# First-batch score tiles 2 and 3 moved to the row-paired matmul form, with the duplicated q columns they need prepared on GpSimd

A Trainium2 kernel in raw Bass, reviewed for correctness before it was run.

## The reference

~~~python
import numpy as np
import jax
import jax.numpy as jnp
def _softmax(x, axis=-1):
    return jax.nn.softmax(x, axis=axis)
def _gelu(x):
    return jax.nn.gelu(x, approximate=True)
def _silu(x):
    return jax.nn.silu(x)
def _sigmoid(x):
    return jax.nn.sigmoid(x)
def _layernorm(x, axis=-1, eps=1e-05):
    m = jnp.mean(x, axis=axis, keepdims=True)
    v = jnp.var(x, axis=axis, keepdims=True)
    return (x - m) / jnp.sqrt(v + eps)
def _scatter_add(tgt, idx, src, axis=0):
    return tgt.at[idx].add(src)
def _segment_sum(src, seg, n):
    return jax.ops.segment_sum(src, seg, n)
kernel_name = 'mk_xattn_seq_d1_seqx_r2_d3dc25'
def setup_inputs(seed: int=0):
    np.random.seed(seed)
    _w = jnp.asarray
    def _rec_inputs():
        import jax
        import jax.numpy as jnp
        _rk = jax.random.key(seed)
        x = -0.0003929 + 0.9999 * jax.random.normal(jax.random.fold_in(_rk, 1), (8, 512, 1024), jnp.float32)
        _lenS = 512 - jax.random.randint(jax.random.fold_in(_rk, 7), (8,), 0, max(1, 512 // 4) + 1, jnp.int32)
        _lenS2 = 512 - jax.random.randint(jax.random.fold_in(_rk, 8), (8,), 0, max(1, 512 // 4) + 1, jnp.int32)
        _ctx_2048P = jax.random.normal(jax.random.fold_in(_rk, 11), (8, 16, 1024), jnp.float32)
        _ctx_2048c = jax.random.dirichlet(jax.random.fold_in(_rk, 511), 0.3 * jnp.ones((16,), jnp.float32), (8, 512))
        _ctx_2048t = jnp.einsum('bsk,bkd->bsd', _ctx_2048c, _ctx_2048P)
        _ctx_2048t = _ctx_2048t * jax.lax.rsqrt(jnp.mean(jnp.square(_ctx_2048t)) + 1e-12) * 0.953939
        ctx_2048 = 2.81802e-05 + 1.00001 * (_ctx_2048t + 0.3 * jax.random.normal(jax.random.fold_in(_rk, 611), (8, 512, 1024), jnp.float32))
        return (x, ctx_2048)
    x, ctx_2048 = _rec_inputs()
    def _L0_xattn_setup():
        import jax, jax.numpy as jnp
        import numpy as np
        B, C1, C2, N = (8, 512, 512, 1024)
        D = C2 // 8
        key = jax.random.key(seed)
        ks = jax.random.split(key, 8)
        s1 = 1.0 / np.sqrt(C1)
        s2 = 1.0 / np.sqrt(C2)
        return {'x1': jax.random.normal(ks[0], (B, C1, N), jnp.float32), 'x2': jax.random.normal(ks[1], (B, C2, N), jnp.float32), 'Wq': jax.random.uniform(ks[2], (D, C1), jnp.float32, -s1, s1), 'bq': jax.random.uniform(ks[3], (D,), jnp.float32, -s1, s1), 'Wk': jax.random.uniform(ks[4], (D, C2), jnp.float32, -s2, s2), 'bk': jax.random.uniform(ks[5], (D,), jnp.float32, -s2, s2), 'Wv': jax.random.uniform(ks[6], (C1, C2), jnp.float32, -s2, s2), 'bv': jax.random.uniform(ks[7], (C1,), jnp.float32, -s2, s2)}
    _L0_xattn_all = _L0_xattn_setup()
    _L0_xattn_in = {k: v for k, v in _L0_xattn_all.items() if k in ('Wq', 'bq', 'Wk', 'bk', 'Wv', 'bv')}
    del _L0_xattn_all
    return {'x': x, 'ctx_2048': ctx_2048, 'L0_xattn_Wq': _L0_xattn_in['Wq'], 'L0_xattn_bq': _L0_xattn_in['bq'], 'L0_xattn_Wk': _L0_xattn_in['Wk'], 'L0_xattn_bk': _L0_xattn_in['bk'], 'L0_xattn_Wv': _L0_xattn_in['Wv'], 'L0_xattn_bv': _L0_xattn_in['bv']}
def reference(x, ctx_2048, L0_xattn_Wq, L0_xattn_bq, L0_xattn_Wk, L0_xattn_bk, L0_xattn_Wv, L0_xattn_bv):
    import jax
    import jax.numpy as jnp
    def _L0_xattn_ref(x1, x2, Wq, bq, Wk, bk, Wv, bv):
        import jax, jax.numpy as jnp
        import numpy as np
        B, C1, C2, N = (8, 512, 512, 1024)
        D = C2 // 8
        q = jnp.einsum('bcn,dc->bnd', x1, Wq) + bq
        k = jnp.einsum('bcn,dc->bdn', x2, Wk) + bk[:, None]
        v = jnp.einsum('bcn,dc->bdn', x2, Wv) + bv[:, None]
        attn = jax.nn.softmax(jnp.einsum('bnd,bdm->bnm', q, k), axis=2)
        attn_out = jnp.einsum('bcm,bnm->bcn', v, attn)
        return attn_out + x1
    x = _L0_xattn_ref(x, ctx_2048, L0_xattn_Wq, L0_xattn_bq, L0_xattn_Wk, L0_xattn_bk, L0_xattn_Wv, L0_xattn_bv)
    return x
_drawn_inputs = setup_inputs
def setup_inputs(seed=0):
    import zlib
    import numpy as np
    out = dict(_drawn_inputs(seed))
    spreads = {}
    factors = {'L0_xattn_bq': 2.746, 'L0_xattn_bk': 8.0}
    for name, (base, spread) in spreads.items():
        noise = np.random.default_rng([zlib.crc32(name.encode()), seed]).standard_normal(out[name].shape)
        drawn = base * np.exp(spread * noise) if base else spread * noise
        out[name] = jnp.asarray(drawn.astype(out[name].dtype))
    for name, factor in factors.items():
        out[name] = (out[name] * factor).astype(out[name].dtype)
    return out
~~~

## The kernel before

This version passed the check below.

Parts that the change does not touch are left out, as marked.

~~~python
from contextlib import ExitStack
import concourse.bass as bass
from concourse import mybir
F32 = mybir.dt.float32
F32R = mybir.dt.float32r
ACT = mybir.ActivationFunctionType
ALU = mybir.AluOpType
AX_X = mybir.AxisListType.X
B, C, N, D = 8, 512, 1024, 64
P = 128
KT = C // P
CT = C // P
MT = N // P
HALVES = 2
NH = N // HALVES
NT = NH // P
ST = HALVES * NT
OG = HALVES * CT
ACC = MT + OG
BANKS = 4
OUTS = 4
WARM = 4
WARM_COLS = 256
Q = 32
NQ = P // Q
PAIRS = MT // 2
DVE_PAIRS = PAIRS // 2 + PAIRS
MOVED = NQ * NQ * 16
SP_STEPS = (0, 1)
ACT_STEPS = (2, 3)
V_BANK0 = (0, 1, 2, 3, 0, 1, 0, 1)
Q_BANK = 3
OUT_BANK = (2, 3, 0, 1)
V_BANK = (2, 3, 0, 1, 2, 3, 0, 1)
ROW_PARTS = 11
ROW_PART = {"out00": 1, "out02": 2, "q": 3, "out10": 4, "k_low": 5, "k_high": 6, "out12": 7,
            "v0": 8, "v2": 9, "v4": 10, "v6": 11}
LAST_MS = 2
VW = C - D
L_MOVES = 2 * NQ * 16
QH = NH // 2
HEAD = KT * P * N
TAIL = KT * P * NH
WKQ = P * C
def build(nc, x1_d, x2_d, bq_d, bk_d, bv_d, front_d, out_d):
# ... lines 46 to 48 left out
    with ExitStack() as ctx:
        def sb(name, shape, dt):
            return ctx.enter_context(nc.sbuf_tensor(name, shape, dt))
        def psum(name, shape):
            return ctx.enter_context(nc.psum_tensor(name, shape, F32))
        def sem(name):
            return ctx.enter_context(nc.semaphore(name))
# ... lines 56 to 65 left out
        pt_lo = sb("pt_lo", [P, MT, NH], F32R)
        q_st = sb("q_st", [P, N], F32R)
        q_dup = sb("q_dup", [P, N], F32R)
        v_sum = sb("v_sum", [P, C], F32)
        k_hh = sb("k_hh", [P, N], F32R)
# ... lines 71 to 82 left out
        bias_v = sb("bias_v", [P, CT], F32)
        negmax = sb("negmax", [P, ST], F32)
        rowsum = sb("rowsum", [P, ST], F32)
        inv = sb("inv", [P, ST], F32)
        v_part = sb("v_part", [P, 2, MT, Q], F32)
        pt_rows = pt_raw[:].rearrange("p i m r -> p m i r")
# ... lines 89 to 106 left out
        s_bqv = sem("s_bqv")
        s_in1 = [sem(f"s_in1_{k}") for k in range(KT)]
        s_in2 = [sem(f"s_in2_{k}") for k in range(KT)]
        s_res = [sem(f"s_res_{i}") for i in range(OUTS)]
        s_out = [sem(f"s_out_{i}") for i in range(OUTS)]
        s_moved = sem("s_moved")
        s_zero = sem("s_zero")
        s_head = [sem(f"s_head_{k}") for k in range(KT)]
        s_tail = [sem(f"s_tail_{j}") for j in range(KT // 2)]
        s_headhi0 = sem("s_headhi0")
        s_headhi = sem("s_headhi")
        s_headlo = sem("s_headlo")
        s_xhi_a = sem("s_xhi_a")
        s_xlo_a = sem("s_xlo_a")
        s_ka = sem("s_ka")
        s_kcross_a = sem("s_kcross_a")
        s_ksum_a = sem("s_ksum_a")
        s_kcopy = sem("s_kcopy")
        s_qa = sem("s_qa")
        s_qcross_a = sem("s_qcross_a")
        s_qsum_a = sem("s_qsum_a")
        s_qhi_a = sem("s_qhi_a")
        s_qlo_a = sem("s_qlo_a")
        s_ident = sem("s_ident")
        s_wkhi = sem("s_wkhi")
        s_wklo = sem("s_wklo")
        s_wqhi = sem("s_wqhi")
        s_wqlo = sem("s_wqlo")
        s_wvhi = sem("s_wvhi")
        s_wvlo = sem("s_wvlo")
        s_x1hi = sem("s_x1hi")
        s_x1lo_e = sem("s_x1lo_e")
        s_x1lo_o = sem("s_x1lo_o")
        s_x2hi = sem("s_x2hi")
        s_x2lo_e = sem("s_x2lo_e")
        s_x2lo_o = sem("s_x2lo_o")
        s_q = sem("s_q")
        s_k = sem("s_k")
        s_qcross = sem("s_qcross")
        s_kcross = sem("s_kcross")
        s_qsum = sem("s_qsum")
        s_ksum = sem("s_ksum")
        s_qhi = sem("s_qhi")
        s_qlo = sem("s_qlo")
        s_qdup_hi = sem("s_qdup_hi")
        s_qdup_lo = sem("s_qdup_lo")
        s_khi = sem("s_khi")
        s_klo = sem("s_klo")
        s_s = sem("s_s")
        s_max = sem("s_max")
        s_exp = sem("s_exp")
        s_inv = sem("s_inv")
        s_norm = sem("s_norm")
        s_blk = sem("s_blk")
        s_phi = sem("s_phi")
        s_plo = sem("s_plo")
        s_plo_odd = sem("s_plo_odd")
        s_used = sem("s_used")
        s_v = sem("s_v")
        s_vhi = sem("s_vhi")
        s_o = sem("s_o")
        s_acc = sem("s_acc")
        s_qdup_b = sem("s_qdup_b")
        s_part_rows = sem("s_part_rows")
        s_last = sem("s_last")
        s_end = sem("s_end")
        s_wkv = sem("s_wkv")
        s_klow = sem("s_klow")
        s_kpre = sem("s_kpre")
        s_khalf = sem("s_khalf")
        s_part = sem("s_part")
        s_part_moved = sem("s_part_moved")
        s_vlo = sem("s_vlo")
        block = ctx.enter_context(nc.Block())
        def first_probs(t):
            return probs0[:, t, :] if t < NT else probs1[:, t - NT, :]
        def t_banks(t):
            return acc_ps[:, 2:4, :] if t < 2 else s_ps[:, t % 2, :, :]
        def turned(t):
            return t_banks(t).rearrange("p a (m r) -> p (a m) r", r=Q)
        def pt_tile(pt, t):
            return pt.rearrange("p m (i t r) -> p t (m i) r", i=NQ, t=NT)[:, t, :, :]
        def turned_blocks(i):
            return blocks[:, :, :, i, :].rearrange("p j m r -> p m j r")
        def pair(pt, j):
            return pt[:, 2 * j:2 * j + 2, :].rearrange("p m (i r) -> p m i r", r=P)
        def by_rows(x, h):
            return x[:, h * NH:(h + 1) * NH].rearrange("p (i t r) -> p t i r", i=NQ, t=NT)
        def tiles(x, h):
            return x[:, h * NH:(h + 1) * NH].rearrange("p (t i r) -> p t i r", i=NQ, t=NT)
        def half_of(b, h):
            return b * HALVES + h
        @block.sync
        def _(sp):
            def load_x1(b, k):
                sp.dma_start(stage1[:, k, :], x1_d[b, k * P:(k + 1) * P, :]).then_inc(s_in1[k], 16)
            def load_x2(b, k):
                sp.dma_start(stage2[:, k, :], x2_d[b, k * P:(k + 1) * P, :]).then_inc(s_in2[k], 16)
            def residual(b, h, c):
                sp.dma_start(o_sb[:, c, :],
                             x1_d[b, c * P:(c + 1) * P, h * NH:(h + 1) * NH]).then_inc(s_res[c], 16)
            def next_residual(b, h, c):
                sp.wait_ge(s_out[c], half_of(b, h) * 16)
                residual(b, h, c)
            def store(b, h, c):
                sp.wait_ge(s_acc, b * ACC + BANKS + MT + h * CT + c + 1)
                sp.dma_start(out_d[b, c * P:(c + 1) * P, h * NH:(h + 1) * NH],
                             o_sb[:, c, :]).then_inc(s_out[c], 16)
            def store_halves(b, c):
                for i in range(2):
                    sp.wait_ge(s_end, i + 1)
                    sp.dma_start(out_d[b, c * P:(c + 1) * P, NH + i * QH:NH + (i + 1) * QH],
                                 o_sb[:, c, i * QH:(i + 1) * QH]).then_inc(s_out[c], 16)
            def move(b, h):
                sp.wait_ge(s_blk, half_of(b, h) * NT + NT)
                for step in SP_STEPS:
                    for i in range(NQ):
                        j = (i + step) % NQ
                        sp.dma_start(pt_raw[j * Q:(j + 1) * Q, i, :, :],
                                     blocks[i * Q:(i + 1) * Q, j, :, :, :].rearrange("p m t r -> p m (t r)")
                                     ).then_inc(s_moved, 16)
            def move_part(b, first):
                sp.wait_ge(s_part, b)
                if not first:
                    sp.wait_ge(s_vlo, b * MT - MT)
# ... lines 232 to 262 left out
                    store_halves(b, 3)
                    return
                next_residual(nb, 0, 0)
                next_residual(nb, 0, 1)
                store(b, 1, 2)
                store(b, 1, 3)
                move(nb, 0)
                next_residual(nb, 0, 2)
                next_residual(nb, 0, 3)
            def head(k):
                sp.dma_start(heads[:, k, :], head_d[k, :, :]).then_inc(s_head[k], 16)
            def tail(j):
                sp.dma_start(stage2[:, j, :], tail_d[j, :, :]).then_inc(s_tail[j], 16)
            head(0)
            head(1)
            sp.dma_start(v_sum[:], wkq_d).then_inc(s_wkq, 16)
            tail(0)
            head(2)
            head(3)
            tail(1)
            load_x1(0, 0)
            sp.dma_start(bias_k[:], bk_d.rearrange("(d a) -> d a", a=1)).then_inc(s_bk, 16)
            for k in range(1, KT):
                load_x1(0, k)
            sp.dma_start(bias_q[:], bq_d.rearrange("(d a) -> d a", a=1)).then_inc(s_bqv, 16)
            sp.dma_start(bias_v[:], bv_d.rearrange("(p c) -> p c", p=P)).then_inc(s_bqv, 16)
            for c in range(CT):
                residual(0, 0, c)
            sp.wait_ge(s_x2lo_e, 2)
            sp.wait_ge(s_x2lo_o, 2)
            batch(0, False, first=True)
            with sp.Fori(1, B - 1) as b:
                batch(b, False)
            batch(B - 1, True)
            for i in range(OUTS):
                sp.wait_ge(s_out[i], 16 * B * HALVES + (16 if i == CT - 1 else 0))
        @block.gpsimd
        def _(pool):
            def low(out, src, hi):
                return nc.gpsimd.tensor_tensor(out, src, hi.bitcast(F32), ALU.subtract)
            nc.gpsimd.memset(ident[:], 0.0).then_inc(s_zero, 1)
            pool.wait_ge(s_zero, 1)
            nc.gpsimd.affine_select(out=ident[:], in_=ident[:], compare_op=ALU.not_equal, fill=1.0, base=0,
                                    pattern=[[-1, P]], channel_multiplier=1).then_inc(s_ident, 1)
            pool.wait_ge(s_wqhi, 1)
            low(wq_s[:, :, D:2 * D], wq_raw, wq_s[:, :, 0:D]).then_inc(s_wqlo, 1)
            def first_k_copies(h):
                cols = slice(h * NH, (h + 1) * NH)
                pool.wait_ge(s_khi, h + 1)
                nc.gpsimd.tensor_copy(k_hh[D:2 * D, cols], k_hh[0:D, cols].bitcast(F32)).then_inc(s_kcopy, 1)
                pool.wait_ge(s_klo, h + 1)
                nc.gpsimd.tensor_copy(k_ll[D:2 * D, cols], k_ll[0:D, cols].bitcast(F32)).then_inc(s_kcopy, 1)
            pool.wait_ge(s_wqlo, 1)
            for h in range(HALVES):
                first_k_copies(h)
            pool.wait_ge(s_kcopy, 4)
            def first_x1_lo_b(k):
                pool.wait_ge(s_x1hi, k + 1)
                low(x0_lo[:, k, NH:N], stage1[:, k, NH:N], x0_hi[:, k, NH:N]).then_inc((s_x1lo_e, s_x1lo_o)[k % 2], 1)
            pool.wait_ge(s_qlo_a, 1)
            first_x1_lo_b(2)
            first_x1_lo_b(3)
            pool.wait_ge(s_headhi0, 2)
            pool.wait_ge(s_wvhi, KT)
            nc.gpsimd.tensor_copy(wk_s[:, :, 2 * D:3 * D], wv_hi[:, :, VW:C].bitcast(F32)).then_inc(s_wkv, 1)
            pool.wait_ge(s_wkv, 1)
            def p_lo(b, j):
                pool.wait_ge(s_phi, half_of(b, 0) * PAIRS + j + 1)
                low(pair(pt_lo, j), pt_rows[:, 2 * j:2 * j + 2, :, :], pair(pt_hi, j)).then_inc(s_plo_odd, 1)
            def x1_lo(b, k):
                pool.wait_ge(s_x1hi, b * KT + k + 1)
                low(xs_lo[:, k, :], stage1[:, k, :], xs_hi[:, k, :]).then_inc((s_x1lo_e, s_x1lo_o)[k % 2], 1)
            def v_low(b, m):
                if m == 0:
                    pool.wait_ge(s_part_moved, b * L_MOVES)
                pool.wait_ge(s_acc, b * ACC + BANKS + m + 1)
                last = vt_lo[:, m, VW:C].rearrange("p (i r) -> p i r", i=2)
                nc.gpsimd.tensor_tensor(last, last.bitcast(F32), v_part[:, :, m, :], ALU.add).then_inc(s_vlo, 1)
            def rest(b):
                for i, k in enumerate((0, 2)):
                    pool.wait_ge(s_x2hi, b * KT + i + 1)
                    low(xs_lo[:, k, :], stage2[:, k, :], xs_hi[:, k, :]).then_inc(s_x2lo_e, 1)
                for m in range(4):
                    v_low(b, m)
                p_lo(b, 1)
                p_lo(b, 3)
                for m in range(4, MT):
                    v_low(b, m)
            pool.wait_ge(s_norm, NT)
            pool.wait_ge(s_qhi, 1)
            nc.gpsimd.tensor_copy(q_dup[D:2 * D, NH:N], q_st[0:D, NH:N].bitcast(F32)).then_inc(s_qdup_b, 1)
            pool.wait_ge(s_qdup_b, 1)
            pool.wait_ge(s_qlo, 1)
            nc.gpsimd.tensor_copy(q_dup[0:D, NH:N], q_st[D:2 * D, NH:N].bitcast(F32)).then_inc(s_qdup_b, 1)
            pool.wait_ge(s_qdup_b, 2)
            for k in range(KT - 1):
                x1_lo(1, k)
            rest(1)
            with pool.Fori(2, B) as b:
                x1_lo(b, 0)
                x1_lo(b, 2)
                rest(b)
        @block.scalar
        def _(act):
            def copy(out, in_):
                return nc.scalar.activation(out, in_, ACT.Copy)
            def round_x1(b, k):
                act.wait_ge(s_in1[k], b * 16 + 16)
                copy(xs_hi[:, k, :], stage1[:, k, :]).then_inc(s_x1hi, 1)
            def round_x2(b, k):
                act.wait_ge(s_in2[k], b * 16)
                copy(xs_hi[:, k, :], stage2[:, k, :]).then_inc(s_x2hi, 1)
            def cross_rows(slot):
                return copy(cross[:], s_ps[D:2 * D, slot, :, :].rearrange("p a n -> p (a n)"))
            def q_cross(b, first):
                act.wait_ge(s_q, b + 1)
                if not first:
                    act.wait_ge(s_part_moved, b * L_MOVES - L_MOVES)
                cross_rows(0).then_inc(s_qcross, 1)
            def first_cross(bank, h):
                return copy(cross[:, h * NH:(h + 1) * NH], bank)
            def first_k_cross_a():
                act.wait_ge(s_ka, 1)
                first_cross(s_ps[D:2 * D, 0, 0, :], 0).then_inc(s_kcross_a, 1)
            def first_k_cross_b():
# ... lines 388 to 401 left out
            def first_q_high_a():
                act.wait_ge(s_qsum_a, 1)
                copy(tiles(q_st[0:D, :], 0), by_rows(full, 0)).then_inc(s_qhi_a, 1)
            def first_q_high_b():
                act.wait_ge(s_qsum, 1)
                copy(tiles(q_st[0:D, :], 1), by_rows(full, 1)).then_inc(s_qhi, 1)
            def q_high(b):
                act.wait_ge(s_qsum, b + 1)
                for h in range(HALVES):
                    copy(tiles(q_st[0:D, :], h), by_rows(full, h)).then_inc(s_qhi, 1)
            def q_second(b):
                act.wait_ge(s_qhi, b * 2 + 1)
                copy(q_dup[D:2 * D, :], q_st[0:D, :].bitcast(F32)).then_inc(s_qdup_hi, 1)
                act.wait_ge(s_qlo, b * 2 + 1)
                copy(q_dup[0:D, :], q_st[D:2 * D, :].bitcast(F32)).then_inc(s_qdup_lo, 1)
            def k_lower(b):
                act.wait_ge(s_qlo, b * 2 + 1)
# ... lines 419 to 426 left out
            def first_exp(t):
                act.wait_ge(s_max, t + 1)
                nc.scalar.activation(first_probs(t), s_ps[:, t % 2, :, :].rearrange("p a n -> p (a n)"),
                                     ACT.Exp, bias=negmax[:, t:t + 1],
                                     accum_out=rowsum[:, t:t + 1]).then_inc(s_exp, 1)
            def first_normalise(t):
                act.wait_ge(s_inv, t + 1)
                nc.scalar.activation(first_probs(t), first_probs(t), ACT.Copy,
                                     scale=inv[:, t:t + 1]).then_inc(s_norm, 1)
            def exp(b, t):
                act.wait_ge(s_max, b * ST + t + 1)
                act.wait_ge(s_blk, b * ST + t - 1)
                nc.scalar.activation(probs[:, t % 2, :], s_ps[:, t % 2, :, :].rearrange("p a n -> p (a n)"),
                                     ACT.Exp, bias=negmax[:, t:t + 1],
                                     accum_out=rowsum[:, t:t + 1]).then_inc(s_exp, 1)
            def scale(b, t):
                act.wait_ge(s_inv, b * ST + t + 1)
                nc.scalar.activation(probs[:, t % 2, :], probs[:, t % 2, :], ACT.Copy,
                                     scale=inv[:, t:t + 1]).then_inc(s_norm, 1)
# ... lines 446 to 594 left out
        def _(dve):
# ... lines 596 to 624 left out
            def first_q_low_a():
                dve.wait_ge(s_qhi_a, 1)
                sub(tiles(q_st[D:2 * D, :], 0), by_rows(full, 0), tiles(q_st[0:D, :], 0)).then_inc(s_qlo_a, 1)
            def first_q_low_b():
                dve.wait_ge(s_qhi, 1)
                sub(tiles(q_st[D:2 * D, :], 1), by_rows(full, 1), tiles(q_st[0:D, :], 1)).then_inc(s_qlo, 1)
            def first_k_low(h):
                dve.wait_ge(s_khi, h + 1)
                cols = slice(h * NH, (h + 1) * NH)
                sub(k_ll[0:D, cols], full[:, cols], k_hh[0:D, cols]).then_inc(s_klo, 1)
            def q_low(b):
                for h in range(HALVES):
                    dve.wait_ge(s_qhi, b * 2 + h)
                    sub(tiles(q_st[D:2 * D, :], h), by_rows(full, h), tiles(q_st[0:D, :], h)).then_inc(s_qlo, 1)
            def k_sum(b):
                dve.wait_ge(s_kpre, b)
# ... lines 641 to 661 left out
            def neg_max(b, t):
                dve.wait_ge(s_s, b * ST + t + 1)
                nc.vector.tensor_reduce(negmax[:, t:t + 1], s_ps[:, t % 2, :, :].rearrange("p a n -> p (a n)"),
                                        AX_X, ALU.max, negate=True).then_inc(s_max, 1)
            def inverse(t, b=0):
                dve.wait_ge(s_exp, b * ST + t + 1)
                nc.vector.reciprocal(inv[:, t:t + 1], rowsum[:, t:t + 1]).then_inc(s_inv, 1)
            def normalise(b, t):
                dve.wait_ge(s_exp, b * ST + t + 1)
                nc.vector.reciprocal(inv[:, t:t + 1], rowsum[:, t:t + 1]).then_inc(s_inv, 1)
                dve.wait_ge(s_inv, b * ST + t + 1)
                nc.vector.tensor_scalar(probs[:, t % 2, :], probs[:, t % 2, :], inv[:, t:t + 1], None,
                                        ALU.mult).then_inc(s_norm, 1)
# ... lines 675 to 683 left out
            def turn(b, t):
                h, i = t // NT, t % NT
                if i == 0:
                    dve.wait_ge(s_moved, half_of(b, h) * MOVED - MOVED)
                dve.wait_ge(s_norm, b * ST + t + 1)
                nc.vector.transpose(turned_blocks(i),
                                    probs[:, t % 2, :].rearrange("p (m j r) -> p m j r", j=NQ, r=Q)).then_inc(s_blk, 1)
# ... lines 691 to 705 left out
            def out_end(b):
                dve.wait_ge(s_acc, b * ACC + ACC + BANKS)
                for i in range(2):
                    cols = slice(i * QH, (i + 1) * QH)
                    dve.wait_ge(s_last, i + 1)
                    nc.vector.tensor_tensor(o_sb[:, CT - 1, cols], s_ps[:, 0, i, 0:QH], o_sb[:, CT - 1, cols],
                                            ALU.add).then_inc(s_end, 1)
            def v_phase(b):
# ... lines 714 to 851 left out
            first_v_lo(5)
            inverse(1)
            first_q_sum_b()
            neg_max(0, 2)
            neg_max(0, 3)
            first_p_lo(0)
            first_normalise(2)
            first_normalise(3)
            first_q_low_b()
            first_p_lo(1)
            first_p_lo(2)
            first_p_lo(3)
            neg_max(0, 4)
            neg_max(0, 5)
            first_v_lo(6)
            first_v_lo(7)
            inverse(4)
            inverse(5)
            neg_max(0, 6)
            neg_max(0, 7)
            first_turn(4)
            inverse(6)
            first_turn(5)
            inverse(7)
            first_turn(6)
            batch(0, False, first=True)
            with dve.Fori(1, B - 1) as b:
                batch(b, False)
            batch(B - 1, True)
        @block.tensor
        def _(pe):
            def row_part(b, name):
                return b * ROW_PARTS + ROW_PART[name]
            def scores(t):
                rows = q_st[:, t * P:(t + 1) * P]
                for h in range(HALVES):
                    cols = slice(h * NH, (h + 1) * NH)
                    nc.tensor.matmul(s_ps[:, t % 2, h, :], rows, k_hh[:, cols], start=True, stop=False)
                    mm = nc.tensor.matmul(s_ps[:, t % 2, h, :], rows, k_ll[:, cols], start=False, stop=True)
                mm.then_inc(s_s, 1)
            def scores_rows(t):
                rows = slice(t * P, (t + 1) * P)
                for q_top, q_low, k in ((q_st, q_dup, k_hh), (q_dup, q_st, k_hh), (q_st, q_dup, k_ll)):
                    nc.tensor.matmul(s_ps[:, t % 2, 0, :], q_top[0:D, rows], k[0:D, 0:NH],
                                     start=(q_top is q_st and k is k_hh), stop=(k is k_ll))
                    mm = nc.tensor.matmul(s_ps[:, t % 2, 1, :], q_low[D:2 * D, rows], k[D:2 * D, NH:N],
                                          start=(q_top is q_st and k is k_hh), stop=(k is k_ll))
                mm.then_inc(s_s, 1)
            def scores_first(b, t):
                if t == 0:
                    pe.wait_ge(s_qsum, b + 1)
                    pe.wait_ge(s_qlo, b * 2 + 1)
                    pe.wait_ge(s_qdup_hi, b)
                    pe.wait_ge(s_qdup_lo, b)
                    pe.wait_ge(s_klo, b * 2 + 2)
                    pe.wait_ge(s_part, b)
                else:
                    pe.wait_ge(s_ksum, b + 1)
                scores_rows(t)
            def scores_next_rows(b, t):
                pe.wait_ge(s_exp, b * ST + t - 1)
                scores_rows(t)
            def scores_next(b, t):
                pe.wait_ge(s_exp, b * ST + t - 1)
                scores(t)
            def v_rows(m, swap, k):
                for x, w in ((xs_hi, wv_hi), (xs_lo, wv_hi), (xs_hi, wv_lo)):
                    width = VW if x is xs_lo else C
                    for side in range(2):
                        rows, tile = slice(side * D, side * D + D), m + (side + swap) % 2
                        mm = nc.tensor.matmul(acc_ps[:, V_BANK[tile], 0:width],
                                              x[rows, k, tile * P:(tile + 1) * P], w[rows, k, 0:width],
                                              start=(swap == 0 and k == 0 and x is xs_hi and w is wv_hi),
                                              stop=(swap == 1 and k == KT - 1 and w is wv_lo))
                        if swap == 1 and k == KT - 1 and w is wv_lo:
                            mm.then_inc(s_v, 1)
                if swap == 0 and k == KT - 1:
                    mm.then_inc(s_part_rows, 1)
            def v_first(b, m):
                pe.wait_ge(s_acc, b * ACC + BANKS - 2 + m)
                for k in range(KT):
                    v_rows(m, 0, k)
            def v_second(b, m):
                pe.wait_ge(s_part_rows, row_part(b - 1, f"v{m}"))
                for k in range(KT):
                    v_rows(m, 1, k)
            def out_rows(b, h, c, swap, m, first=False):
                if m == 0 and swap == 0:
                    pe.wait_ge(s_acc, b * ACC + BANKS + MT + h * CT + c - 2)
                if m == 0 and swap == 1:
                    pe.wait_ge(s_part_rows, row_part(b, f"out{h}{c}"))
                if c == 0 and swap == 0:
                    if h == 0 and first:
                        pe.wait_ge(s_acc, BANKS + m + 1)
                    elif h == 0:
                        pe.wait_ge(s_vlo, b * MT - MT + m + 1)
                    if m % 2 == 0 and not (first and h == 0):
                        j = m // 2
                        if h == 1:
                            pe.wait_ge(s_plo, b * DVE_PAIRS + PAIRS // 2 + j + 1)
                        elif j % 2 == 0:
                            pe.wait_ge(s_plo, b * DVE_PAIRS + j // 2 + 1)
                        else:
                            pe.wait_ge(s_plo_odd, b * 2 + j // 2 + 1)
                for v, p in ((vt_hi, pt_hi), (vt_hi, pt_lo), (vt_lo, pt_hi)):
                    for side in range(2):
                        rows, group = slice(side * D, side * D + D), c + (side + swap) % 2
                        mm = nc.tensor.matmul(acc_ps[:, OUT_BANK[group], :],
                                              v[rows, m, group * P:(group + 1) * P], p[rows, m, :],
                                              start=(swap == 0 and m == 0 and v is vt_hi and p is pt_hi),
                                              stop=(swap == 1 and m == MT - 1 and v is vt_lo))
                        if swap == 1 and m == MT - 1 and v is vt_lo:
                            mm.then_inc(s_o, 1)
                if swap == 0 and m == MT - 1:
                    mm.then_inc(s_part_rows, 1)
                elif swap == 1 and c == 2 and m % 2 and m < MT - 1:
                    mm.then_inc(s_used, 1)
            def out_alone(b, c):
                cols = slice(c * P, (c + 1) * P)
                for m in range(MT):
                    if m == 0:
                        pe.wait_ge(s_acc, b * ACC + BANKS + MT + CT + c - 3)
                    if c == 0 and m % 2 == 0:
                        pe.wait_ge(s_plo, b * DVE_PAIRS + PAIRS // 2 + m // 2 + 1)
                    for v, p in ((vt_hi, pt_hi), (vt_hi, pt_lo), (vt_lo, pt_hi)):
                        mm = nc.tensor.matmul(acc_ps[:, OUT_BANK[c], :], v[:, m, cols], p[:, m, :],
                                              start=(m == 0 and v is vt_hi and p is pt_hi),
                                              stop=(m == MT - 1 and v is vt_lo))
                mm.then_inc(s_o, 1)
            def out_last(b, c):
# ... lines 982 to 990 left out
                for i in range(2):
                    part = slice(i * QH, (i + 1) * QH)
                    for m in range(MT - LAST_MS, MT):
                        for v, p in ((vt_hi, pt_hi), (vt_hi, pt_lo), (vt_lo, pt_hi)):
                            mm = nc.tensor.matmul(s_ps[:, 0, i, 0:QH], v[:, m, cols], p[:, m, part],
                                                  start=(m == MT - LAST_MS and v is vt_hi and p is pt_hi),
                                                  stop=(m == MT - 1 and v is vt_lo))
                    mm.then_inc(s_last, 1)
            def q_rows(b, swap):
                if swap:
                    pe.wait_ge(s_part_rows, row_part(b - 1, "q"))
                else:
                    pe.wait_ge(s_exp, b * ST - 1)
                for k in range(KT):
                    if not swap:
# ... lines 1006 to 1023 left out
            def k_next(b):
# ... lines 1025 to 1029 left out
                mm.then_inc(s_part_rows, 1)
                pe.wait_ge(s_exp, b * ST)
                for k in range(KT):
                    mm = k_rows(wk_both, xs_hi, 1, 0, k)
# ... lines 1034 to 1042 left out
            def batch(b, last, first=False):
                nb = b + 1
                for m in range(MT):
                    if first and m == 4:
                        scores_next_rows(0, 6)
                    if first and m == 5:
                        scores_next_rows(0, 7)
                    out_rows(b, 0, 0, 0, m, first)
                for m in range(MT):
# ... lines 1052 to 1079 left out
                for m in range(MT):
                    if m == 1:
                        scores_next_rows(nb, 2)
                    if m == 5:
                        scores_next_rows(nb, 3)
                    out_rows(b, 1, 2, 1, m)
                scores_next_rows(nb, 4)
                pe.wait_ge(s_acc, nb * ACC + BANKS - 2)
                v_rows(0, 0, 0)
                v_rows(0, 0, 1)
                scores_next_rows(nb, 5)
                v_rows(0, 0, 2)
                v_rows(0, 0, 3)
                v_first(nb, 2)
                v_second(nb, 0)
                scores_next_rows(nb, 6)
                v_second(nb, 2)
                scores_next_rows(nb, 7)
                v_first(nb, 4)
                v_first(nb, 6)
# ... lines 1100 to 1152 left out
                    pe.wait_ge((s_x1lo_e, s_x1lo_o)[k % 2], k // 2 + 1)
                first_q(k, 1, acc_ps[:, Q_BANK, :])
            zeros = nc.const_aps.tensor_like(0.0, probs[:, 0, 0:WARM_COLS])
            for i in range(WARM):
                nc.tensor.matmul(s_ps[:, 1, i % 2, 0:WARM_COLS], zeros[:, 0:P], zeros, start=True, stop=True)
            pe.wait_ge(s_acc, BANKS)
            pe.wait_ge(s_headhi0, 2)
            pe.wait_ge(s_wvhi, 1)
            first_v_term(0, xs_hi, wv_hi, s_headhi)
            pe.wait_ge(s_headlo, 1)
            first_v_term(0, xs_lo, wv_hi)
            pe.wait_ge(s_wvlo, 1)
            first_v_term(0, xs_hi, wv_lo)
            pe.wait_ge(s_headhi, 2)
            pe.wait_ge(s_wvhi, 2)
            first_v_term(1, xs_hi, wv_hi)
            pe.wait_ge(s_headlo, 2)
            first_v_term(1, xs_lo, wv_hi)
            pe.wait_ge(s_wklo, 1)
            first_k(0, 0)
            first_k(1, 0)
            pe.wait_ge(s_wvlo, 2)
            first_v_term(1, xs_hi, wv_lo)
            pe.wait_ge(s_x2lo_e, 1)
            first_k(0, 1)
            pe.wait_ge(s_x2lo_o, 1)
            first_k(1, 1)
            pe.wait_ge(s_headlo, 3)
            first_k(2, 0)
            pe.wait_ge(s_wvhi, 3)
            first_v_term(2, xs_hi, wv_hi)
            pe.wait_ge(s_wvlo, 3)
            first_v_term(2, xs_hi, wv_lo)
            pe.wait_ge(s_headlo, 4)
            first_k(3, 0)
            first_v_term(2, xs_lo, wv_hi)
            pe.wait_ge(s_wvlo, KT)
            first_v_last(0)
            first_v_last(1)
            pe.wait_ge(s_wqlo, 1)
            pe.wait_ge(s_x1lo_e, 1)
            first_q_a(0)
            first_v_last(2)
            first_q_a(1)
            pe.wait_ge(s_x2lo_e, 2)
            first_k(2, 1)
            pe.wait_ge(s_x2lo_o, 2)
            first_k(3, 1)
            first_v_last(3)
            first_q_a(2)
            first_q_a(3)
            first_v_group(4)
            first_v_group(5, range(0, 2))
            pe.wait_ge(s_kcopy, 4)
            pe.wait_ge(s_qlo_a, 1)
            scores(0)
            pe.wait_ge(s_qsum_a, 1)
            scores(1)
            first_v_group(5, range(2, KT))
            pe.wait_ge(s_acc, BANKS + 4)
            for k in range(KT):
                first_q_b(k)
            scores_next(0, 2)
            scores_next(0, 3)
            pe.wait_ge(s_ident, 1)
            first_turn(0)
            first_v_group(6)
            first_turn(1)
            first_turn(2)
            first_turn(3)
            first_v_group(7)
            pe.wait_ge(s_qdup_b, 2)
            pe.wait_ge(s_plo, 2)
            scores_rows(4)
            pe.wait_ge(s_plo_odd, 2)
            scores_rows(5)
            batch(0, False, first=True)
            with pe.Fori(1, B - 1) as b:
                batch(b, False)
            batch(B - 1, True)
_INS = ["x", "ctx_2048", "L0_xattn_Wq", "L0_xattn_bq", "L0_xattn_Wk", "L0_xattn_bk", "L0_xattn_Wv", "L0_xattn_bv"]
def kernel(**inputs):
    import numpy as _np
    import concourse.bacc as _bacc
    from concourse import mybir as _mybir
    from concourse.bass_utils import run_bass_kernel_spmd as _run
    nc = _bacc.Bacc("TRN2", target_bir_lowering=False, num_devices=1, dynamic_dma_scratch_size=2048)
    x, ctx, wq, bq, wk, bk, wv, bv = [_np.asarray(inputs[name]) for name in _INS]
    def by_tile(w):
        return w.T.reshape(KT, P, -1)
    first = ctx[0].reshape(KT, P, N)
    head = _np.concatenate((first[:, :, 0:NH], by_tile(wv)), axis=2)
    tail = first[:, :, NH:N].reshape(KT // 2, 2, P, NH).transpose(0, 2, 1, 3).reshape(KT // 2, P, N)
    wkq = _np.concatenate([by_tile(w).transpose(1, 0, 2).reshape(P, KT * D) for w in (wk, wq)], axis=1)
    arrays = {
        "in_x_dram": x,
        "in_ctx_dram": ctx,
        "in_bq_dram": bq,
        "in_bk_dram": bk,
        "in_bv_dram": bv.reshape(CT, P).T.reshape(C),
        "in_front_dram": _np.concatenate([a.reshape(-1) for a in (head, wkq, tail)]),
    }
    arrays = {name: _np.ascontiguousarray(a) for name, a in arrays.items()}
    args = [nc.dram_tensor(name, a.shape, _mybir.dt.from_np(a.dtype), kind="ExternalInput").ap()
            for name, a in arrays.items()]
    out = nc.dram_tensor("out_dram", (B, C, N), F32, kind="ExternalOutput").ap()
    build(nc, *args, out)
    r = _run(nc, [arrays], core_ids=[0])
    return r.results[0]["out_dram"]
~~~

## The change

In the prologue, score tiles 2 and 3 of batch 0 used the full-contraction form: four 128-row matmuls per tile, one product of which (low times low) the row form drops. The change computes them with `scores_rows`, which runs three pairs of 64-row matmuls on the two row halves of the array, as tiles 4 to 7 already do. GpSimd therefore copies columns `QH:NH` of `q_st` crosswise into `q_dup`, counted by a new semaphore `s_qdup_a`. The unused helper `scores_next` is removed.

~~~diff
--- before.py
+++ after.py
@@ -165,8 +165,9 @@
         s_v = sem("s_v")
         s_vhi = sem("s_vhi")
         s_o = sem("s_o")
         s_acc = sem("s_acc")
+        s_qdup_a = sem("s_qdup_a")
         s_qdup_b = sem("s_qdup_b")
         s_part_rows = sem("s_part_rows")
         s_last = sem("s_last")
         s_end = sem("s_end")
@@ -321,8 +322,13 @@
                 low(x0_lo[:, k, NH:N], stage1[:, k, NH:N], x0_hi[:, k, NH:N]).then_inc((s_x1lo_e, s_x1lo_o)[k % 2], 1)
             pool.wait_ge(s_qlo_a, 1)
             first_x1_lo_b(2)
             first_x1_lo_b(3)
+            pool.wait_ge(s_qhi_a, 1)
+            nc.gpsimd.tensor_copy(q_dup[D:2 * D, QH:NH], q_st[0:D, QH:NH].bitcast(F32)).then_inc(s_qdup_a, 1)
+            pool.wait_ge(s_qdup_a, 1)
+            nc.gpsimd.tensor_copy(q_dup[0:D, QH:NH], q_st[D:2 * D, QH:NH].bitcast(F32)).then_inc(s_qdup_a, 1)
+            pool.wait_ge(s_qdup_a, 2)
             pool.wait_ge(s_headhi0, 2)
             pool.wait_ge(s_wvhi, KT)
             nc.gpsimd.tensor_copy(wk_s[:, :, 2 * D:3 * D], wv_hi[:, :, VW:C].bitcast(F32)).then_inc(s_wkv, 1)
             pool.wait_ge(s_wkv, 1)
@@ -910,11 +916,8 @@
                 scores_rows(t)
             def scores_next_rows(b, t):
                 pe.wait_ge(s_exp, b * ST + t - 1)
                 scores_rows(t)
-            def scores_next(b, t):
-                pe.wait_ge(s_exp, b * ST + t - 1)
-                scores(t)
             def v_rows(m, swap, k):
                 for x, w in ((xs_hi, wv_hi), (xs_lo, wv_hi), (xs_hi, wv_lo)):
                     width = VW if x is xs_lo else C
                     for side in range(2):
@@ -1211,10 +1214,11 @@
             first_v_group(5, range(2, KT))
             pe.wait_ge(s_acc, BANKS + 4)
             for k in range(KT):
                 first_q_b(k)
-            scores_next(0, 2)
-            scores_next(0, 3)
+            pe.wait_ge(s_qdup_a, 2)
+            scores_next_rows(0, 2)
+            scores_next_rows(0, 3)
             pe.wait_ge(s_ident, 1)
             first_turn(0)
             first_v_group(6)
             first_turn(1)
~~~

## The check

The check is the build for the chip, then a run in the instruction-level simulator with its race detector on. The run must end, and the outputs must be finite and agree with the reference within bounds. The ways it can end:

A. it passes
B. a data race: two accesses to the same memory (SBUF, PSUM or DRAM) that nothing orders, a PSUM bank conflict among them
C. a semaphore race: a wait that different increments can meet, or an increment or clear that is not ordered with a wait and can change what the wait sees
D. deadlock or hang: instructions wait on each other for ever, whether the build finds the cycle, the simulator stops, or the run times out
E. NaN or inf turns up in an output or on the way
F. wrong values: finite, but they differ from the reference by more than the check allows
G. a read of memory that was never written or still holds another tile's data, or an access out of bounds
H. the build refuses the kernel: no space, an operand or instruction that the hardware rules do not allow, or a check of the builder such as low-precision accumulation
I. the chip stops the program with an error

## The review, before the run

**New reads of `q_dup` (highest risk).** `scores_rows(t)` reads columns `t*P:(t+1)*P`. Tile 2 takes 256..383 and tile 3 takes 384..511. `QH = NH // 2 = 256` and `NH = 512`, so `QH:NH` covers exactly those columns.
- Both halves are filled: `q_dup[D:2 * D, QH:NH]` from `q_st[0:D]` (high), and `q_dup[0:D, QH:NH]` from `q_st[D:2 * D]` (low).
- Columns 0..255 stay unwritten, but tiles 0 and 1 still use `scores(0)` and `scores(1)`, which do not read `q_dup`.

**Producers of the copies.** GpSimd has passed `pool.wait_ge(s_qlo_a, 1)` and now also `pool.wait_ge(s_qhi_a, 1)`. These are the increments of `first_q_low_a` and `first_q_high_a`, which write half 0 of `q_st` through `tiles(..., 0)`. That view places tile t at columns t*128, matching the reader.

**Semaphore count.** `s_qdup_a` has one producer. Copy one makes it 1, GpSimd waits for 1, and copy two makes it 2. PE waits for 2 once, outside any loop. No other increment can meet the wait.

**Deadlock.** The copies follow `first_x1_lo_b(3)` and wait only on ACT and DVE work that precedes `s_qlo_a`, which GpSimd already waited for.
- PE waits for `s_qlo_a` before `scores(0)`. Its `first_q_b` calls before the new wait already wait on the `s_x1lo_e`/`s_x1lo_o` counts that GpSimd feeds.
- The `s_qa` → `s_qsum_a` → `s_qhi_a` → `s_qlo_a` chain starts at `first_q_a`, earlier in PE order. No cycle is added.

**Later overwrites.** In batch 1, `q_high` and `q_low` rewrite `q_st`, and `q_second` rewrites all of `q_dup`.
- PE issues tiles 2 and 3 after `s_qdup_a` ≥ 2. They raise `s_s`, DVE's `neg_max` waits on that, and ACT's `first_exp` waits on `s_max`.
- Both writers are therefore behind GpSimd's reads and writes and PE's reads.
- The later GpSimd copies touch only `NH:N`.

**k operands.** `scores_rows` needs both partition halves of `k_hh` and `k_ll`. PE waited `s_kcopy` ≥ 4, which covers both column halves of both tensors.

**PSUM.** Upper rows write `s_ps[:, t % 2, 0, :]` and lower rows write `s_ps[:, t % 2, 1, :]`, so the two row tiles use different banks. The Trainium skill's page on PSUM makes two row tiles in one bank the dangerous case.
- `scores_next_rows` keeps the old wait: `s_exp` ≥ 1 for tile 2 and ≥ 2 for tile 3. The slot has been read before it is reused.
- The start flag is true only for the first pair, once per bank. The later pairs accumulate.
- `s_s` is still raised once per tile.

**Numerics.** The terms are high·high, low·high and high·low. Only low·low is lost, as in every other row-form tile. `q_st` already holds values rounded to `F32R`, so the copy should add no rounding.

**Same-engine hazards and legality.** The copies shift between partitions 0..63 and 64..127. The existing `NH:N` copies do this with the same operation, dtypes and bitcast. The second copy reads `q_st`, not the first copy's output. The Trainium skill's GPSIMD reference requires a semaphore for dependence across Pool cores, and the waits more than satisfy it.

**Build.** No new SBUF or PSUM is used. The shown declarations plus the few left out come to about ninety semaphores, under the 256 on the core, of which some are reserved. In the shown text `scores_next` had only the two replaced calls. A call in an omitted line would be a name error at build.

**Least trusted place.** The omitted allocation and alias lines. `q_dup[:, QH:NH]` was idle throughout batch 0 and is now written early. If a prologue buffer were a view of those bytes, the copies would overwrite it or race with it. `q_dup` is declared as its own tensor, and no shown line treats it as scratch.

Chances: A 91%, B 3%, C 1%, D 1%, E 0.5%, F 1.5%, G 0.5%, H 1%, I 0.5%.

Forecast: A

## The result

The version failed with a data race.

~~~text
RaceCondition: Serialization hazard (Pool instruction with Q7 core 4 writing SBUF partitions 64-79 then Pool instruction with Q7 core 0 writing SBUF partitions 64-79): the earlier instruction is Pool instruction #14 and engine Pool is only synchronized with Pool instructions through #12 when the current instruction issues; two Q7 cores both reading, or both writing, the same 16 SBUF partitions at the same time can corrupt data and hang the Pool engine (seen on trn2 hardware). Make the Pool engine wait for the earlier instruction's completion before it issues the current one.
Earlier instruction:
I-384 :  PL TensorTensor wait:S[s_x1hi]>=4 out=[dt.float32r@pt_lo_set+3584:[[4096, 128], [1, 512]]] in=[dt.float32@stage1_set+3584:[[4096, 128], [1, 512]], dt.float32@pt_hi_set+3584:[[4096, 128], [1, 512]]] op=AluOpType.subtract  update:S[s_x1lo_o]++1
Current instruction:
I-386 :  PL TensorCopy wait:S[s_qhi_a]>=1 out=[dt.float32r@q_dup_set+65792:[[1024, 64], [1, 256]]] in=[dt.float32@q_st_set+256:[[1024, 64], [1, 256]]]  update:S[s_qdup_a]++1
~~~

## The repair

A later version passed the same check. Against the failing version:

~~~diff
--- before.py
+++ after.py
@@ -317,18 +317,20 @@
             for h in range(HALVES):
                 first_k_copies(h)
             pool.wait_ge(s_kcopy, 4)
             def first_x1_lo_b(k):
                 pool.wait_ge(s_x1hi, k + 1)
                 low(x0_lo[:, k, NH:N], stage1[:, k, NH:N], x0_hi[:, k, NH:N]).then_inc((s_x1lo_e, s_x1lo_o)[k % 2], 1)
             pool.wait_ge(s_qlo_a, 1)
             first_x1_lo_b(2)
             first_x1_lo_b(3)
+            pool.wait_ge(s_x1lo_e, 2)
+            pool.wait_ge(s_x1lo_o, 2)
             pool.wait_ge(s_qhi_a, 1)
             nc.gpsimd.tensor_copy(q_dup[D:2 * D, QH:NH], q_st[0:D, QH:NH].bitcast(F32)).then_inc(s_qdup_a, 1)
             pool.wait_ge(s_qdup_a, 1)
             nc.gpsimd.tensor_copy(q_dup[0:D, QH:NH], q_st[D:2 * D, QH:NH].bitcast(F32)).then_inc(s_qdup_a, 1)
             pool.wait_ge(s_qdup_a, 2)
             pool.wait_ge(s_headhi0, 2)
             pool.wait_ge(s_wvhi, KT)
             nc.gpsimd.tensor_copy(wk_s[:, :, 2 * D:3 * D], wv_hi[:, :, VW:C].bitcast(F32)).then_inc(s_wkv, 1)
             pool.wait_ge(s_wkv, 1)
~~~

## Why

**The two instructions.** The earlier one, I-384, is `first_x1_lo_b(3)`. It waits for `s_x1hi` ≥ 4, raises `s_x1lo_o`, and writes 128 partitions at offset 3584 = 3·1024 + 512, which is k = 3, column `NH`. The output prints as `pt_lo_set`, so `x0_lo` lies in that buffer.

The current one, I-386, is the first new copy, `nc.gpsimd.tensor_copy(q_dup[D:2 * D, QH:NH], q_st[0:D, QH:NH].bitcast(F32))`. Its output offset 65792 = 64·1024 + 256 is partition 64, column 256. Its input starts at partition 0.

**Why they collide.** The two outputs share no byte. The conflict is over which Q7 core writes which group of 16 partitions. In the full-width subtract, core 4 writes partitions 64–79. The copy moves partitions 0–63 to 64–127, and the message has core 0 writing 64–79. Nothing stops core 0 from finishing its share of the subtract and starting the copy while core 4 is still writing.

**Why nothing ordered them.** Between the two stands only `pool.wait_ge(s_qhi_a, 1)`. ACT raises that count in `first_q_high_a`, and DVE waits for it in `first_q_low_a` before raising `s_qlo_a`. Pool had already waited for `s_qlo_a` before it issued either subtract, so the new wait says nothing about their completion.

The message puts I-384 at #14 and Pool's knowledge at #12. That fits `first_x1_lo_b(2)` as #13 and `pool.wait_ge(s_kcopy, 4)` as the last wait that covered earlier Pool work. The printed lines do not account for the absolute numbers.

**Why the version before passed.** There, the Pool instruction after these subtracts was the `wk_s` copy over all partitions without a shift, so each core kept its own partitions. The shifting copies were fenced:
- `pool.wait_ge(s_wqlo, 1)` stands before `first_k_copies`.
- `pool.wait_ge(s_kcopy, 4)` stands after them.
- `pool.wait_ge(s_wkv, 1)` stands after the `wk_s` copy and before the `NH:N` copies.

The change fenced its two copies from each other and from what follows, by `s_qdup_a` 1 and 2, but not from what precedes them.

**The repair.** It adds `pool.wait_ge(s_x1lo_e, 2)` and `pool.wait_ge(s_x1lo_o, 2)` before the copy. The subtracts for k = 2 and k = 3 raise these counts on completion. The wait on `s_x1lo_o` covers I-384, and the one on `s_x1lo_e` covers the subtract before it. PE uses the same count: for k = 2 and 3 its `k // 2 + 1` is 2.

This is a cure, because the copy is now issued only after the earlier writes have landed. It is also what the message asks for. The whole diff is these two lines, and the version passed. The first copy's own `s_qhi_a` wait and the two `s_qdup_a` waits are unchanged and play no part in it.

**Not settled.** Whether the `s_x1lo_o` wait alone would pass was not run. Each core takes its instructions in order, so completion of I-384 on all cores should imply completion of the subtract before it. The message's "through #12" suggests that the checker credits that, but does not prove it. The producers of the first increment of each count lie in lines left out, so that 2 proves both subtracts done rests on PE's use of the counts and on the passing run.

## On a chip

It can go wrong there: the tool message says that two Q7 cores writing the same 16 partitions at once can corrupt data and hang the Pool engine, and that this was seen on trn2 hardware. The Trainium skill's GPSIMD Engine Reference supports the overlap, since a core starts the next Pool instruction as soon as its own share of the last is done. No chip run of this kernel is shown.

## The review in hindsight

The miss is in this step: "The Trainium skill's GPSIMD reference requires a semaphore for dependence across Pool cores, and the waits more than satisfy it." It took the hazard to be a dependence through bytes, and examined only the first new copy against the second. The pair of `first_x1_lo_b(3)` and the first copy was never tested for a wait on the former's completion.

The same paragraph cited the existing copies as precedent: "The existing `NH:N` copies do this with the same operation, dtypes and bitcast." It compared the instructions but not the fences around them.

The printed code held the clue. `pool.wait_ge(s_wqlo, 1)` stands before `first_k_copies`, although those copies never read `wq_s`. `pool.wait_ge(s_kcopy, 4)` stands before subtracts that read no k data. Waits with no data reason in the printed lines, on both sides of a partition-shifting copy, suggest that the shift itself needs fencing. The exact rule on two cores both reading, or both writing, one 16-partition group is stated only by the tool message.

The review's checks of columns, of the `s_qdup_a` count and of the PSUM banks are not contradicted by the run.

## What to carry to other kernels

When a Pool instruction whose input and output start in different partitions is inserted, check it against every earlier and later Pool instruction that no wait yet separates from it, even if they share no bytes. A pair needs a wait that proves the earlier one complete, or an explicit drain between the two, if different Q7 cores would both read, or both write, the same 16 partitions; a dependence through bytes across cores needs one as well. A wait on another engine's count does not serve unless that count can only rise after the Pool instruction has completed. When copying an existing pattern, copy the waits around it too, and ask what a wait without a data reason is for.
